# A change to a kernel

A Trainium2 kernel in raw Bass. Each change is traced through the code before it is run; then its result is given, and at the end why.

## The inputs

The reference program's inputs, by name, type and shape:

~~~text
x: float32 [8, 256, 256]
ctx_1024: float32 [8, 256, 256]
mask_BxSxS2_ik0: int32 [8, 256, 256]
L0_xattn_Wq: float32 [256, 256]
L0_xattn_Wk: float32 [256, 256]
L0_xattn_Wv: float32 [256, 256]
L0_xattn_bv: float32 [256]
L0_xattn_Wo: float32 [256, 256]
L0_xattn_bo: float32 [256]
L0_ffn_weight: float32 [256, 256]
L1_xattn_Wq: float32 [256, 256]
L1_xattn_bq: float32 [256]
L1_xattn_Wk: float32 [256, 256]
L1_xattn_bk: float32 [256]
L1_xattn_Wv: float32 [256, 256]
L1_xattn_bv: float32 [256]
L1_xattn_Wo: float32 [256, 256]
L1_xattn_bo: float32 [256]
L1_ffn_gate_w: float32 [16, 256]
L1_ffn_w_gate: float32 [16, 256, 128]
L1_ffn_w_up: float32 [16, 256, 128]
L1_ffn_w_down: float32 [16, 128, 256]
L1_ffn_ws_gate: float32 [256, 256]
L1_ffn_ws_up: float32 [256, 256]
L1_ffn_ws_down: float32 [256, 256]
L2_xattn_Wq: float32 [256, 256]
L2_xattn_bq: float32 [256]
L2_xattn_Wk: float32 [256, 256]
L2_xattn_bk: float32 [256]
L2_xattn_Wv: float32 [256, 256]
L2_xattn_bv: float32 [256]
L2_xattn_qn_scale: float32 [256]
L2_xattn_qn_bias: float32 [256]
L2_xattn_kn_scale: float32 [256]
L2_xattn_kn_bias: float32 [256]
L2_xattn_vn_scale: float32 [256]
L2_xattn_vn_bias: float32 [256]
L2_xattn_Wo: float32 [256, 256]
L2_xattn_bo: float32 [256]
L2_ffn_w_gate: float32 [1024, 256]
L2_ffn_w_up: float32 [1024, 256]
L2_ffn_w_down: float32 [256, 1024]
L3_ffn_qweights: int32 [6, 256, 256]
L3_ffn_scales: float32 [6, 256, 16]
L3_ffn_biases: float32 [6, 256]
L3_ffn_lora_a: float32 [6, 32, 256]
L3_ffn_lora_b: float32 [6, 256, 32]
L3_ffn_ln_gamma: float32 [3, 256]
L3_ffn_ln_beta: float32 [3, 256]
~~~

## The kernel

This version passes the check below. Parts that the changes do not touch are left out, as marked.

~~~python
from contextlib import ExitStack
import concourse.bass as bass
from concourse import mybir
F32 = mybir.dt.float32
BF16 = mybir.dt.bfloat16
I32 = mybir.dt.int32
ALU = mybir.AluOpType
ACT = mybir.ActivationFunctionType
AX = mybir.AxisListType
P = 128
B, S, D = 8, 256, 256
KT = D // P
H, DH = 16, 16
NB = 2
STEPS = B // NB
TOK = NB * S
NT = TOK // P
# ... lines 18 to 23 stand in the diff
GROUP = 16
NBLK = 3
HG = 4
HPG = H // HG
# ... lines 28 to 31 left out
KROWS = NSPLIT * DH
KALL = KROWS + 2
NEG = -1e30
SCALE = DH ** -0.5
ROUND = 1.5 * 2.0 ** 23
LN_EPS = 1e-5
L2_EPS = 1e-6
CLIP = 1e-5
Q_MAX = 127.0
W_L0Q, W_L0K, W_L0V, W_L0F, W_L1Q, W_L1K, W_L1V, W_L2Q, W_L2K, W_L2V = range(10)
W_QKV = ((W_L0Q, W_L0K, W_L0V), (W_L1Q, W_L1K, W_L1V), (W_L2Q, W_L2K, W_L2V))
(V_L0BV, V_L0BO, V_L1BV, V_L1BO, V_L2BQ, V_L2BK, V_L2BV, V_L2VS, V_L2VB, V_L2BO, V_L3B) = range(11)
V_BV = (V_L0BV, V_L1BV)
V_BO = (V_L0BO, V_L1BO, V_L2BO)
N_VEC = V_L3B + 6
# ... lines 47 to 51 left out
    def step(self, key):
        self.order.setdefault(key, len(self.order))
        return self.sem, self.unit
    def at(self, i, key):
        if self.known is None:
            return self.sem, 1
        done = self.unit * (self.known[key] + 1) + self.head
        return self.sem, done if i is None else i * (self.unit * len(self.known)) + done
# ... lines 60 to 62 left out
def build(nc, known, x_d, ctx_t_d, ctx_d, mask_d, mask_t_d, w_d, wo_d, vec_d, col_d, gate_d,
          expert_d, wq_gate_d, wq_up_d, wq_down_d, w3_d, scale3_d, la_d, lb_d, out_d):
    made = {}
    with ExitStack() as ctx:
        def sb(name, shape, dt=F32):
            return ctx.enter_context(nc.sbuf_tensor(name, shape, dt))
# ... lines 69 to 74 left out
        vec = sb("vec", [P, N_VEC, D])
        col = sb("col", [P, N_COL, KT])
        gate_w = sb("gate_w", [P, KT, E])
        expert = sb("expert", [P, RING, 3 * D])
# ... lines 79 to 89 left out
        ctx_t = sb("ctx_t", [P, NB, KT, S])
# ... lines 91 to 100 left out
        probs = sb("probs", [P, 2 * HPG, SJ * S])
# ... lines 102 to 126 left out
        held = sb("held", [P, 1])
        wsum = sb("wsum", [P, 3])
# ... lines 129 to 136 stand in the diff
        y_tok, v_tok = [[work[:, s, n, :].rearrange("p (a d) -> p a d", a=SJ) for s in range(NB)] for n in range(2)]
        o_tok = y_tok
        y_t = o_t = [work[:, s, 1, :].rearrange("p (k t) -> p k t", k=KT) for s in range(NB)]
        h_tok = ctx_n
        xq = [parts[:, 0, s, :, :] for s in range(NB)]
        xq_t = [parts[:, 1, s, :, :] for s in range(NB)]
        raw_w = [probs[:, 0:4, :].rearrange("p a t -> p (a t)"), probs[:, 4:8, :].rearrange("p a t -> p (a t)"),
                 work[:, :, :, :].rearrange("p a b t -> p (a b t)")]
        scale3 = k_st[:, :, :, :, :].bitcast(F32).rearrange("p s h m t -> p (s h m t)")[:, 0:KT * 6 * D].rearrange(
            "p (k n o) -> p k n o", k=KT, n=6)
        lora = q_st[:, :, :, :, :].bitcast(F32).rearrange("p s h m t -> p (s h m t)")
        la = lora[0:R_LORA, 0:6 * D].rearrange("r (n d) -> r n d", n=6)
        lb = lora[0:R_LORA, 6 * D:12 * D].rearrange("r (n d) -> r n d", n=6)
# ... lines 150 to 158 left out
        turn = {use: 0 for use in banks}
# ... lines 160 to 180 left out
        def wait_drained(eng, i, key):
            eng.wait_ge(*drained[bank_of[key]].at(i, key))
# ... lines 183 to 207 left out
        ln_done = per_stream("ln_done")
        tok_made = signal("tok_made")
# ... lines 210 to 214 left out
        v_ready = per_stream("v_ready")
# ... lines 216 to 222 left out
        silu_done = signal("silu_done")
# ... lines 224 to 229 left out
        A, B = range(NB)
        def attention(part, L, s):
            part.maxima(L, s, 0)
            yield 0
            part.rows(L, s, 0)
# ... lines 235 to 255 stand in the diff
            part.output(L, s, 1)
            yield 8
            part.values(L, s, 3)
            part.output(L, s, 2)
            yield 9
            part.output(L, s, 3)
        def beside_next(part, gap, L, s):
            if gap == 0:
                part.project_in(L, s)
# ... lines 265 to 282 stand in the diff
                part.project_in(2, s)
# ... lines 284 to 296 stand in the diff
            elif gap == 7:
                part.down(s * SJ)
            elif gap == 8:
                part.down(s * SJ + 1)
                part.ln("l3a", s)
            elif gap == 9:
                part.turn("l3a", s)
                part.q(3, s)
        def opening(part):
            part.load(A)
            part.ln("l0a", A)
            part.kv(0, A)
            part.turn("l0a", A)
            part.q(0, A)
# ... lines 311 to 323 stand in the diff
                beside_next(part, gap, 0, A)
            for gap in attention(part, 1, A):
                beside_next(part, gap, 0, B)
            for e in range(RING):
                part.expert(e)
            for gap in attention(part, 1, B):
                if gap == 0:
# ... lines 331 to 353 stand in the diff
                    part.q_turn(B)
            for gap in attention(part, 2, B):
                beside_quantised(part, gap, A)
# ... lines 357 to 426 stand in the diff
        def diag_kind(L, j):
            return 2 if L == 1 else (1 if j == 0 else 0)
# ... lines 429 to 433 left out
            return (what, L, s)
        def split_bias(what, m):
# ... lines 436 to 442 stand in the diff
            pe.wait_ge(*const_ready.at(None, "last"))
            pe.wait_ge(*abs_sum.at(None, 2))
            mm(ps[:, 0, 0:3], ones[:, :], wsum[:, :], start=True, stop=True).then_inc(*sum_all.step("all"))
            pe.wait_ge(*load["la"].at(None, 0))
            pe.wait_ge(*load["lb"].at(None, 0))
            for n in range(2 * NBLK):
# ... lines 449 to 451 left out
                for kt in range(KT):
                    last = mm(ps[:, bank, kt * D:(kt + 1) * D], la[:, n, kt * P:(kt + 1) * P], lb[:, n, :],
# ... lines 454 to 466 left out
            def token_out(key, weight, act_t):
                t = claim(pe, i, key)
                for a in range(SJ):
                    for kt in range(KT):
                        last = mm(t[:, a * D:(a + 1) * D], act_t[:, kt, a * P:(a + 1) * P], weight[:, kt, :],
                                  start=kt == 0, stop=kt == KT - 1)
                last.then_inc(*tile_filled(key))
# ... lines 474 to 498 left out
            def turn_max(L, s, hg):
                wait_drained(pe, i, ("m", L, s, hg, HPG - 1))
                t = claim(pe, i, ("t", L, s, hg), "m")
                nc.tensor.transpose(t[0:HPG * SJ, 0:P], neg_max[:, hg, :], ident[:, :]).then_inc(
# ... lines 503 to 521 left out
            def values_of(L, s, hg):
                if hg == 0:
                    if L < 2:
                        wait_drained(pe, i, ("v", L, s))
                    else:
                        pe.wait_ge(*v_ready[s].at(i, (L, s, SJ - 1)))
                t = claim(pe, i, ("o", L, s, hg), "o")
                wait_all_drained(pe, i, [("s", L, s, hg, h4) for h4 in range(HPG)])
# ... lines 530 to 543 left out
            class Part:
                def load(s):
                    pass
                masks = store = route = others = ln = quantise = expert = project_add = ffn0_add = lambda *_: None
                def kv(L, s):
                    if L == 3:
                        return
                    if L == 0:
                        pe.wait_ge(*ctx_in[s].at(i, 0))
                    if L < 2:
# ... lines 554 to 560 stand in the diff
                def turn(p, s):
                    pe.wait_ge(*ln_done[s].at(i, (p, s, SJ - 1)))
                    turn_tokens(("xt", p, s), (h_tok if p == "l3f" else xn)[:, mine(s), :])
                def q(L, s):
# ... lines 565 to 567 left out
                    if L < 2:
                        feature_out(("q", L, s), W_QKV[L][0], xn_t[:, s, :, :])
                    else:
                        token_out(("q", L, s), w[:, W_L2Q, :, :], xn_t[:, s, :, :])
                def q_turn(s):
                    pe.wait_ge(*ln_done[s].at(i, ("q", s, SJ - 1)))
                    turn_tokens(("qt", 2, s), y_tok[s])
# ... lines 575 to 582 left out
                def rows(L, s, hg):
                    turn_max(L, s, hg)
                def scores(L, s, hg):
                    for h4 in range(HPG):
                        score(L, s, hg, h4)
                def values(L, s, hg):
# ... lines 589 to 591 left out
                def project_in(L, s):
                    if L == 3:
                        return
                    wait_drained(pe, i, ("ot", L, s, HG - 1))
                    turn_tokens(("op", L, s), o_tok[s])
                def project_out(L, s):
                    pe.wait_ge(*load["wo"].at(None, 0))
                    wait_drained(pe, i, ("op", L, s))
                    token_out(("wo", L, s), wo[:, L, :, :], o_t[s])
                def ffn0(s):
                    wait_drained(pe, i, ("xt", "l0f", s))
                    token_out(("f0", s), w[:, W_L0F, :, :], xn_t[:, s, :, :])
                def logits(s):
                    wait_drained(pe, i, ("xt", "l1f", s))
                    pe.wait_ge(*load["gate"].at(None, 0))
                    t = claim(pe, i, ("logit", s))
                    for a in range(SJ):
                        for kt in range(KT):
                            last = mm(t[:, a * E:(a + 1) * E], xn_t[:, s, kt, a * P:(a + 1) * P], gate_w[:, kt, :],
                                      start=kt == 0, stop=kt == KT - 1)
                    last.then_inc(*tile_filled(("logit", s)))
                def moe():
                    moe_order(Part)
                def up(e, s):
                    wait_drained(pe, i, ("xt", "l1f", s))
                    pe.wait_ge(*expert_in[e % RING].at(i, e))
                    t = claim(pe, i, ("eu", e, s), "up")
                    for n in range(2):
                        for kt in range(KT):
                            c0 = n * D + kt * INNER_E
                            last = mm(t[:, n * S:(n + 1) * S], expert[:, e % RING, c0:c0 + INNER_E], xn_t[:, s, kt, :],
                                      start=kt == 0, stop=kt == KT - 1)
                    last.then_inc(*tile_filled(("eu", e, s)))
                def expert_down(e, s):
# ... lines 626 to 632 stand in the diff
                    pe.wait_ge(*xq_ready.at(i, (s, SJ - 1)))
                    t = claim(pe, i, ("xq", s)).bitcast(BF16)
# ... lines 635 to 639 left out
                def hidden(T):
                    s, a = divmod(T, SJ)
                    wait_drained(pe, i, ("xq", s))
                    for c in range(2):
                        for name, weight in (("hg", wq_gate), ("hu", wq_up)):
                            t = claim(pe, i, (name, T, c))
                            for kt in range(KT):
                                last = mm(t, xq_t[s][:, kt, a * P:(a + 1) * P], weight[:, kt, c * 512:(c + 1) * 512],
                                          start=kt == 0, stop=kt == KT - 1)
                            last.then_inc(*tile_filled((name, T, c)))
                def down(T):
# ... lines 651 to 657 left out
                    for k in range(INNER // P):
                        last = mm(t[:, 0:D], hid_t[T][:, k, :], wq_down[:, k, :], start=k == 0, stop=k == INNER // P - 1)
                    last.then_inc(*tile_filled(("hd", T)))
                def block_in(n, s):
                    if n:
                        wait_drained(pe, i, ("z", n - 1, s))
# ... lines 664 to 672 stand in the diff
            with pe.Fori(0, STEPS) as step:
                i = step
# ... lines 675 to 678 left out
        def _(act):
# ... lines 680 to 685 left out
            def split_hi(what, L, s):
# ... lines 687 to 691 left out
                if key is None:
                    nc.scalar.activation(hi, ctx_t[:, s, :, :], ACT.Copy).then_inc(*part_hi[s].step((what, L, s)))
# ... lines 694 to 717 left out
            class Part:
                def load(s):
                    pass
                def kv(L, s):
                    if L == 2:
                        return
                    if L == 0:
                        act.wait_ge(*ctx_in[s].at(i, 0))
                    split_hi("k", L, s)
                def kv_turn(s):
                    split_hi("k", 2, s)
                def turn(p, s):
# ... lines 730 to 734 left out
                def q_turn(s):
                    split_hi("q", 2, s)
                def scores(L, s, hg):
                    exps(L, s, hg)
                def values(L, s, hg):
# ... lines 740 to 742 left out
                def project_in(L, s):
                    if L < 3:
                        drain(("op", L, s), o_t[s])
                def logits(s):
                    pass
                def route(s):
                    act.wait_ge(*route.at(i, ("shift", s)))
                    nc.scalar.activation(logit[:, mine(s), :], logit[:, mine(s), :], ACT.Exp).then_inc(*route_exp.step(s))
# ... lines 751 to 759 stand in the diff
                    wait_filled(act, i, ("xq", s))
                    nc.scalar.activation(xq_t[s], tile_of(("xq", s)).bitcast(BF16)[:, 0:KT * S].rearrange(
                        "p (k t) -> p k t", t=S), ACT.Copy).then_inc(*tile_drained(("xq", s)))
                def hidden(T):
# ... lines 764 to 768 left out
                def down(T):
                    wait_filled(act, i, ("ht", T))
                    nc.scalar.activation(hid_t[T], tile_of(("ht", T)).bitcast(BF16).rearrange(
                        "p (k t) -> p k t", k=INNER // P), ACT.Copy).then_inc(*tile_drained(("ht", T)))
# ... lines 773 to 785 stand in the diff
                i = step
# ... lines 787 to 790 left out
        def _(dve):
            V = nc.vector
            for n, name in enumerate(("wq_gate", "wq_up", "wq_down")):
                dve.wait_ge(*load[name].at(None, 0))
                V.tensor_reduce(wsum[:, n:n + 1], raw_w[n], AX.X, ALU.add, apply_absolute_value=True).then_inc(*abs_sum.step(n))
            dve.wait_ge(*sum_all.at(None, "all"))
            V.tensor_scalar(w_unit[:, :], ps[:, 0, 0:3], 1.0 / (D * INNER), CLIP, ALU.mult, ALU.max).then_inc(*prep.step("unit"))
# ... lines 798 to 801 left out
            for n in range(3):
                V.tensor_scalar(raw_w[n], raw_w[n], w_scale[:, n:n + 1], ROUND, ALU.mult, ALU.add).then_inc(*prep.step(("round", n)))
# ... lines 804 to 817 left out
            for n in range(2 * NBLK):
                V.tensor_scalar(w3[:, n, :, :], w3[:, n, :, :].bitcast(I32), 1.0 / 7.5, -1.0, ALU.mult, ALU.add).then_inc(
                    *prep.step(("deq", n)))
            for n in range(2 * NBLK):
                dve.wait_ge(*prep.at(None, ("deq", n)))
                V.tensor_tensor(w3[:, n, :, :], w3[:, n, :, :], scale3[:, :, n, :], ALU.mult).then_inc(*prep.step(("mul", n)))
            for n in range(2 * NBLK):
                dve.wait_ge(*prep.at(None, ("mul", n)))
                dve.wait_ge(*lora_done.at(None, n))
                V.tensor_tensor(w3[:, n, :, :], ps[:, 1 + n % 4, :].rearrange("p (k o) -> p k o", k=KT), w3[:, n, :, :],
                                ALU.add).then_inc(*lora_used.step(n))
# ... lines 829 to 834 left out
            dve.wait_ge(*load["vec"].at(None, 0))
# ... lines 836 to 838 left out
            def spread(n, many):
                return vec[:, n, :].unsqueeze(1).to_broadcast([P, many, D])
            def layer_norm(key, s, src, dst, eps, heads_last=False):
                for a in range(SJ):
                    V.bn_stats(bn[:, s * SJ + a, :], src[:, a, :]).then_inc(*ln_stats[s].step((key, s, a)))
                dve.wait_ge(*ln_stats[s].at(i, (key, s, SJ - 1)))
                hold()
                for a in range(SJ):
                    V.bn_aggr(mv[:, s * SJ + a, :], bn[:, s * SJ + a, :]).then_inc(*ln_moments[s].step((key, s, a)))
                dve.wait_ge(*ln_moments[s].at(i, (key, s, SJ - 1)))
                V.tensor_scalar(var_eps[:, mine(s)], mv[:, mine(s), 1], eps, None, ALU.add).then_inc(*ln_var[s].step((key, s)))
                dve.wait_ge(*ln_rstd[s].at(i, (key, s)))
                for a in range(SJ):
                    T = s * SJ + a
                    out, inp = dst[:, a, :], src[:, a, :]
                    if heads_last:
                        out = out.rearrange("p (m d h) -> p h m d", m=2, d=DH)
                        inp = inp.rearrange("p (h m d) -> p h m d", m=2, d=DH)
                    V.tensor_scalar(out, inp, mv[:, T, 0:1], rstd[:, T:T + 1], ALU.subtract, ALU.mult).then_inc(
                        *ln_done[s].step((key, s, a)))
            def with_bias(key, n_vec, dst):
                wait_filled(dve, i, key)
                V.tensor_tensor(dst, tile_of(key).rearrange("p (a d) -> p a d", a=SJ),
                                spread(n_vec, SJ), ALU.add).then_inc(*tile_drained(key))
                wait_drained(dve, i, key)
            def split_rest(what, L, s):
# ... lines 865 to 867 left out
                if L == 2 or key is None:
                    V.tensor_tensor(rest, rest if L == 2 else ctx_t[:, s, :, :], hi, ALU.subtract).then_inc(
# ... lines 870 to 881 left out
            def add(key, s, out=x, base=x):
                wait_filled(dve, i, key)
                V.tensor_tensor(out[:, mine(s), :], tile_of(key).rearrange("p (a d) -> p a d", a=SJ), base[:, mine(s), :],
                                ALU.add).then_inc(*tile_drained(key))
# ... lines 886 to 917 left out
            def normalise(L, s, hg):
# ... lines 919 to 922 left out
                V.reciprocal(inv, t[:, :, :, DH]).then_inc(*inverted.step((L, s, hg)))
                dve.wait_ge(*inverted.at(i, (L, s, hg)))
                out = o_tok[s][:, :, hg * HPG * DH:(hg + 1) * HPG * DH].rearrange("p a (h d) -> p a h d", d=DH)
                V.tensor_tensor(out, t[:, :, :, 0:DH], inv.unsqueeze(3).to_broadcast([P, SJ, HPG, DH]), ALU.mult).then_inc(
# ... lines 927 to 929 left out
            class Part:
                def load(s):
                    pass
                def masks():
                    dve.wait_ge(*mask_in.at(i, 1))
                    for n, out in enumerate((mask_s, mask_t)):
                        V.tensor_scalar(out[:, :, :, :].rearrange("p b j t -> p (b j t)"), mask_int[n], 0, NEG,
                                        ALU.is_equal, ALU.mult).then_inc(*mask_ready.step(n))
                def kv(L, s):
                    if L < 2:
                        split_rest("k", L, s)
                        wait_filled(dve, i, ("v", L, s))
                        for a in range(SJ):
                            done = V.tensor_tensor(
                                v[:, s * SJ + a, :, 0:DH],
                                tile_of(("v", L, s))[:, a * D:(a + 1) * D].rearrange("p (h d) -> p h d", d=DH),
                                vec[:, V_BV[L], :].rearrange("p (h d) -> p h d", d=DH), ALU.add)
                        done.then_inc(*tile_drained(("v", L, s)))
# ... lines 948 to 962 stand in the diff
                        dve.wait_ge(*pv_done.at(i, (L - 1, s, HG - 1)))
# ... lines 964 to 969 stand in the diff
                    wait_x(p, s)
                    layer_norm(p, s, x[:, mine(s), :], (h_tok if p == "l3f" else xn)[:, mine(s), :], LN_EPS,
                               heads_last=p == "l3a")
                def q(L, s):
                    if L == 2:
                        with_bias(("q", L, s), V_L2BQ, y_tok[s])
                        layer_norm("q", s, y_tok[s], y_tok[s], L2_EPS)
                    else:
                        split_rest("q", L, s)
                def q_turn(s):
                    split_rest("q", 2, s)
                def maxima(L, s, hg):
                    reduce_maxima(L, s, hg)
                def rows(L, s, hg):
                    max_rows(L, s, hg)
                def output(L, s, hg):
                    normalise(L, s, hg)
                    if L == 3 and hg == HG - 1:
                        V.tensor_tensor(x[:, mine(s), :], x[:, mine(s), :], o_tok[s], ALU.add).then_inc(
                            *o_ready.step(s))
                def project_add(L, s):
                    dve.wait_ge(*x_bias[s].at(i, (L, s)))
                    add(("wo", L, s), s)
                def ffn0_add(s):
                    add(("f0", s), s)
                def logits(s):
                    pass
                def route(s):
# ... lines 998 to 1007 left out
                    V.tensor_reduce(lsum[:, sl], logit[:, sl, :], AX.X, ALU.add).then_inc(*route.step(("sum", s)))
# ... lines 1009 to 1011 left out
                    V.tensor_tensor(score[:, sl, 0:E], logit[:, sl, :], lsum[:, sl].unsqueeze(2).to_broadcast([P, SJ, E]),
                                    ALU.mult).then_inc(*route.step(("score", s)))
# ... lines 1014 to 1025 left out
                    V.scalar_tensor_tensor(combine[:, sl, :], marked[:, sl, 0:E], 1.5, score[:, sl, 0:E], ALU.is_ge,
                                           ALU.mult).then_inc(*route.step(("combine", s)))
                    dve.wait_ge(*route.at(i, ("combine", s)))
# ... lines 1029 to 1035 stand in the diff
                def expert_down(e, s):
                    wait_filled(dve, i, ("ed", e, s))
                    if e == 0:
                        dve.wait_ge(*ln_done[s].at(i, ("l1f", s, SJ - 1)))
                    else:
                        wait_drained(dve, i, ("ed", e - 1, s))
                    for a in range(SJ):
                        T = s * SJ + a
                        part = tile_of(("ed", e, s))[:, a * D:(a + 1) * D]
                        if e < E:
                            done = V.scalar_tensor_tensor(x[:, T, :], part, combine[:, T, e:e + 1], x[:, T, :],
                                                          ALU.mult, ALU.add)
                        else:
                            done = V.tensor_tensor(x[:, T, :], part, x[:, T, :], ALU.add)
                    done.then_inc(*tile_drained(("ed", e, s)))
                def quantise(s):
                    sl = mine(s)
                    dve.wait_ge(*ln_done[s].at(i, ("l2f", s, SJ - 1)))
                    V.tensor_reduce(amax[:, sl], xn[:, sl, :], AX.X, ALU.max, apply_absolute_value=True).then_inc(*quant.step(("amax", s)))
                    dve.wait_ge(*quant.at(i, ("amax", s)))
                    V.tensor_scalar(amax[:, sl], amax[:, sl], CLIP, 1.0 / Q_MAX, ALU.max, ALU.mult).then_inc(*quant.step(("clip", s)))
                    dve.wait_ge(*quant.at(i, ("clip", s)))
                    V.reciprocal(qscale[:, sl], amax[:, sl]).then_inc(*quant.step(("scale", s)))
                    V.tensor_scalar(dq_up[:, sl], amax[:, sl], w_unit[:, 1:2], None, ALU.mult).then_inc(*quant.step(("dq_up", s)))
                    V.tensor_scalar(dq_gate[:, sl], amax[:, sl], w_unit[:, 0:1], None, ALU.mult).then_inc(*quant.step(("dq_gate", s)))
                    dve.wait_ge(*quant.at(i, ("dq_gate", s)))
                    for a in range(SJ):
                        T = s * SJ + a
                        V.tensor_scalar(xn[:, T, :], xn[:, T, :], qscale[:, T:T + 1], ROUND, ALU.mult, ALU.add).then_inc(
# ... lines 1065 to 1071 left out
                def hidden(T):
                    h = hid[T]
                    for c in range(2):
# ... lines 1075 to 1077 left out
                        V.scalar_tensor_tensor(cs, tile_of(("hu", T, c)), dq_up[:, T:T + 1], cs, ALU.mult, ALU.mult).then_inc(
# ... lines 1079 to 1083 left out
                    V.tensor_scalar(hm, hm, CLIP, 1.0 / Q_MAX, ALU.max, ALU.mult).then_inc(*quant.step(("hclip", T)))
                    dve.wait_ge(*quant.at(i, ("hclip", T)))
                    V.reciprocal(hscale[:, T:T + 1], hm).then_inc(*quant.step(("hscale", T)))
                    V.tensor_scalar(dq_down[:, T:T + 1], hm, w_unit[:, 2:3], None, ALU.mult).then_inc(*quant.step(("dqd", T)))
                    dve.wait_ge(*quant.at(i, ("dqd", T)))
                    V.tensor_scalar(h, h, hscale[:, T:T + 1], ROUND, ALU.mult, ALU.add).then_inc(*quant.step(("hround", T)))
                    dve.wait_ge(*quant.at(i, ("hround", T)))
                    V.tensor_scalar(hid_q[:, T, :], h, ROUND, Q_MAX, ALU.subtract, ALU.min).then_inc(*hid_ready.step(T))
                def down(T):
                    wait_filled(dve, i, ("hd", T))
                    V.scalar_tensor_tensor(x[:, T, :], tile_of(("hd", T))[:, 0:D], dq_down[:, T:T + 1], x[:, T, :],
                                           ALU.mult, ALU.add).then_inc(*tile_drained(("hd", T)))
                def block_in(n, s):
                    with_bias(("y", n, s), V_L3B + 2 * n, y_tok[s])
                    layer_norm(("y", n), s, y_tok[s], xn[:, mine(s), :], LN_EPS)
                def block_out(n, s):
                    dve.wait_ge(*x_bias[s].at(i, ("f3", n, s)))
# ... lines 1101 to 1107 stand in the diff
                layers(Part)
                for ahead in closing(Part):
                    i = step + 1 if ahead else step
        @block.gpsimd
        def _(pool):
# ... lines 1113 to 1115 left out
            def select(key, after, out, pattern, base, mult, op, fill):
                pool.wait_ge(*const_ready.at(None, after))
                G.affine_select(out=out, in_=out, compare_op=op, fill=fill, base=base, pattern=pattern,
                                channel_multiplier=mult).then_inc(*const_ready.step(key))
# ... lines 1120 to 1132 left out
            clear("last", v[:, :, :, DH:DH + 1], 1.0)
# ... lines 1134 to 1136 left out
            pool.wait_ge(*load["vec"].at(None, 0))
            i = 0
            def power(key, s):
                pool.wait_ge(*ln_var[s].at(i, (key, s)))
                G.tensor_tensor(rstd[:, mine(s)], var_eps[:, mine(s)], neg_half[:, mine(s)], ALU.pow).then_inc(*ln_rstd[s].step((key, s)))
# ... lines 1142 to 1144 left out
                    *part_lo[s].step((what, L, s)))
            class Part:
# ... lines 1147 to 1155 stand in the diff
                    power(p, s)
                    if p in ("l0a", "l1a", "l2a"):
                        L = int(p[1])
                        pool.wait_ge(*ln_done[s].at(i, (p, s, SJ - 1)))
                        G.tensor_tensor(x[:, mine(s), :], x[:, mine(s), :], vec[:, V_BO[L], :].unsqueeze(1).to_broadcast([P, SJ, D]),
                                        ALU.add).then_inc(*x_bias[s].step((L, s)))
                def q(L, s):
                    if L == 2:
                        power("q", s)
                    else:
                        split_low("q", L, s)
                def q_turn(s):
                    split_low("q", 2, s)
                def moe():
                    moe_order(Part)
                def block_in(n, s):
                    wait_drained(pool, i, ("h", n, s) if n else ("xt", "l3f", s))
                    G.tensor_tensor(h_tok[:, mine(s), :], h_tok[:, mine(s), :],
                                    vec[:, V_L3B + 2 * n + 1, :].unsqueeze(1).to_broadcast([P, SJ, D]),
                                    ALU.add).then_inc(*x_bias[s].step(("f3", n, s)))
                    power(("y", n), s)
                    if n == NBLK - 1:
                        pool.wait_ge(*x_bias[s].at(i, ("f3", n, s)))
# ... lines 1179 to 1185 stand in the diff
                layers(Part)
                for ahead in closing(Part):
                    i = step + 1 if ahead else step
        @block.sync
        def _(sp):
# ... lines 1191 to 1196 left out
            for kt in range(KT):
                sp.dma_start(scale3[:, kt, :, :].rearrange("p n o -> p (n o)"),
                             scale3_d[kt].unsqueeze(1).to_broadcast([P // GROUP, GROUP, 6 * D])).then_inc(*load["scale3"].step(kt))
            sp.dma_start(vec[:, :, :], vec_d.unsqueeze(0).to_broadcast([P, N_VEC, D])).then_inc(*load["vec"].step(0))
# ... lines 1201 to 1217 left out
            def load_expert(e):
                sp.dma_start(expert[:, e % RING, :], expert_d[:, e, :]).then_inc(*expert_in[e % RING].step(e))
# ... lines 1220 to 1224 left out
            class Part:
                def load(s):
                    sp.wait_ge(*stored[s].before(i))
                    sp.dma_start(ctx_t[:, s, :, :].rearrange("p k t -> p (k t)"), ctx_t_d[i, s]).then_inc(*ctx_in[s].step(0))
                    sp.dma_start(x[:, mine(s), :], x_d[i, :, mine(s), :]).then_inc(*x_in[s].step(0))
                def others():
# ... lines 1231 to 1234 left out
                def expert(e):
                    load_expert(e)
                def kv(L, s):
                    if L != 2:
                        stack("k", L, s, k_st, SPLIT_K)
                def kv_turn(s):
                    stack("k", 2, s, k_st, SPLIT_K)
# ... lines 1242 to 1244 left out
                def q_turn(s):
                    stack("q", 2, s, q_st, SPLIT_Q)
                def rows(L, s, hg):
                    load_max(L, s, hg)
                def moe():
                    moe_order(Part)
                def expert_down(e, s):
                    if s == NB - 1 and e + RING < ES:
                        wait_filled(sp, i, ("ed", e, s))
                        load_expert(e + RING)
                def store(s):
# ... lines 1256 to 1262 stand in the diff
                layers(Part)
                for ahead in closing(Part):
# ... lines 1265 to 1267 left out
    return {n: s.order for n, s in made.items()}
def heads_inside(a, axis):
    import numpy as np
    shape = a.shape
    a = a.reshape(*shape[:axis], H // 2, 2, DH, *shape[axis + 1:])
    return np.ascontiguousarray(np.moveaxis(a, axis, axis + 2)).reshape(shape)
def lay_out(t):
    import numpy as np
    t = {n: np.asarray(a) for n, a in t.items()}
    def rows(a):
        return a.reshape(-1, P, a.shape[1]).transpose(1, 0, 2).reshape(P, -1)
# ... lines 1279 to 1287 left out
    for pre, turn in (("L0", True), ("L1", True), ("L2", False)):
# ... lines 1289 to 1295 left out
    vec = np.stack([t["L0_xattn_bv"], t["L0_xattn_bo"], t["L1_xattn_bv"], t["L1_xattn_bo"], perm(t["L2_xattn_bq"]),
# ... lines 1297 to 1305 left out
    down = np.concatenate([t["L1_ffn_w_down"], t["L1_ffn_ws_down"].reshape(2, INNER_E, D)]).transpose(1, 0, 2)
    expert = np.concatenate([experts("gate"), experts("up"), down], axis=2)
# ... lines 1308 to 1310 left out
    ctx_t = heads_inside(ctx, 2).reshape(STEPS, NB, S, KT, P).transpose(0, 1, 4, 3, 2).reshape(STEPS, NB, P, -1)
# ... lines 1312 to 1328 left out
    for _ in range(2):
# ... lines 1330 to 1337 left out
~~~

## The check

Each version is built for the chip and then run in the instruction-level simulator with its race detector on. The run must end, and the outputs must be finite and agree with the reference within bounds. A version can fail by a data race, a semaphore race, a deadlock, NaN or inf, wrong values, a read of memory that it has not written, or a refusal by the build. The simulator fills memory that was never written with NaN and refuses most reads of bytes that still belong to an earlier tile.

## Change 1, to the kernel above

~~~diff
--- before.py
+++ after.py
@@ -18,6 +18,7 @@
 SJ = S // P
 E, TOP_K, INNER_E = 16, 2, 128
 ES = E + 2
+AHEAD = 4
 RING = 6
 INNER = 1024
 R_LORA = 32
@@ -129,8 +130,8 @@
         w_unit = sb("w_unit", [P, 3])
         w_scale = sb("w_scale", [P, 3])
         mask_int = [hid_q[:, 2 * n:2 * n + 2, :].bitcast(I32).rearrange("p a t -> p (a t)") for n in range(2)]
-        silu_g = [probs[:, n // 2, (n % 2) * S:(n % 2 + 1) * S] for n in range(4)]
-        act_e = [probs[:, 2 + n // 2, (n % 2) * S:(n % 2 + 1) * S] for n in range(4)]
+        silu_g = [probs[:, n // 2, (n % 2) * S:(n % 2 + 1) * S] for n in range(AHEAD * NB)]
+        act_e = [probs[:, HPG + n // 2, (n % 2) * S:(n % 2 + 1) * S] for n in range(AHEAD * NB)]
         hid = expert[:, :, :].rearrange("p r c -> p (r c)")
         hid = [hid[:, T * INNER:(T + 1) * INNER] for T in range(NT)]
         hid_t = [work[:, T // SJ, T % SJ, :].bitcast(BF16).rearrange("p (k t) -> p k t", k=INNER // P) for T in range(NT)]
@@ -235,21 +236,21 @@
             part.maxima(L, s, 1)
             yield 1
             part.scores(L, s, 0)
+            part.rows(L, s, 1)
             yield 2
-            part.rows(L, s, 1)
             part.maxima(L, s, 2)
             yield 3
             part.scores(L, s, 1)
+            part.rows(L, s, 2)
             part.values(L, s, 0)
             yield 4
-            part.rows(L, s, 2)
             part.maxima(L, s, 3)
             yield 5
             part.scores(L, s, 2)
+            part.rows(L, s, 3)
+            yield 6
             part.values(L, s, 1)
             part.output(L, s, 0)
-            yield 6
-            part.rows(L, s, 3)
             yield 7
             part.scores(L, s, 3)
             part.values(L, s, 2)
@@ -265,18 +266,19 @@
             elif gap == 1:
                 part.kv(L + 1, s)
                 part.project_out(L, s)
+            elif gap == 3:
                 part.project_add(L, s)
                 part.ln("l0f", s)
-            elif gap == 3:
+            elif gap == 4:
                 part.turn("l0f", s)
-            elif gap == 4:
+            elif gap == 5:
                 part.ffn0(s)
-            elif gap == 5:
+            elif gap == 6:
                 part.ffn0_add(s)
                 part.ln("l1a", s)
-            elif gap == 6:
+            elif gap == 7:
                 part.turn("l1a", s)
-            elif gap == 7:
+            elif gap == 8:
                 part.q(L + 1, s)
         def beside_quantised(part, gap, s):
             if gap == 0:
@@ -284,13 +286,13 @@
             elif gap == 1:
                 part.kv(3, s)
                 part.project_out(2, s)
+            elif gap == 2:
                 part.project_add(2, s)
                 part.ln("l2f", s)
             elif gap == 3:
                 part.quantise(s)
             elif gap == 4:
                 part.quantised(s)
-            elif gap == 5:
                 part.hidden(s * SJ)
             elif gap == 6:
                 part.hidden(s * SJ + 1)
@@ -311,13 +313,13 @@
         def layers(part):
             part.load(B)
             for gap in attention(part, 0, A):
-                if gap == 0:
-                    part.ln("l0a", B)
-                elif gap == 1:
+                if gap == 1:
                     part.kv(0, B)
                 elif gap == 3:
+                    part.ln("l0a", B)
+                elif gap == 4:
                     part.turn("l0a", B)
-                elif gap == 5:
+                elif gap == 6:
                     part.q(0, B)
             part.others()
             for gap in attention(part, 0, B):
@@ -331,23 +333,17 @@
                     part.project_in(1, A)
                 elif gap == 1:
                     part.project_out(1, A)
+                elif gap == 3:
                     part.project_add(1, A)
                     part.ln("l1f", A)
-                elif gap == 3:
+                elif gap == 4:
                     part.turn("l1f", A)
+                elif gap == 5:
+                    part.logits(A)
+                elif gap == 6:
                     part.masks()
-                elif gap == 4:
-                    part.logits(A)
-                elif gap == 5:
+                elif gap == 7:
                     part.route(A)
-                elif gap == 6:
-                    part.kv(2, A)
-                elif gap == 9:
-                    part.kv_turn(A)
-            part.project_in(1, B)
-            part.project_out(1, B)
-            part.project_add(1, B)
-            part.ln("l1f", B)
             part.moe()
             for gap in attention(part, 2, A):
                 if gap == 3:
@@ -357,70 +353,96 @@
             for gap in attention(part, 3, A):
                 beside_quantised(part, gap, B)
             for gap in attention(part, 3, B):
-                if gap == 0:
+                if gap == 1:
                     part.ln("l3f", A)
-                elif gap == 1:
+                elif gap == 2:
                     part.turn("l3f", A)
-                elif gap == 2:
+                elif gap == 3:
                     part.block_in(0, A)
                 elif gap == 4:
+                    part.block_turn(0, A)
+                elif gap == 5:
                     part.block_out(0, A)
                 elif gap == 6:
                     part.block_in(1, A)
+                elif gap == 7:
+                    part.block_turn(1, A)
                 elif gap == 8:
                     part.block_out(1, A)
+                elif gap == 9:
+                    part.block_in(2, A)
         def closing(part):
             yield 0
             part.ln("l3f", B)
-            part.block_in(2, A)
+            part.block_turn(2, A)
             part.turn("l3f", B)
             part.block_out(2, A)
             part.block_in(0, B)
             part.store(A)
-            part.block_out(0, B)
             yield 1
             part.load(A)
             yield 0
+            part.block_turn(0, B)
+            part.block_out(0, B)
             part.block_in(1, B)
+            yield 1
+            part.kv(0, A)
+            yield 0
+            part.block_turn(1, B)
             part.block_out(1, B)
             yield 1
             part.ln("l0a", A)
-            part.kv(0, A)
             yield 0
             part.block_in(2, B)
             yield 1
             part.turn("l0a", A)
             part.q(0, A)
             yield 0
+            part.block_turn(2, B)
             part.block_out(2, B)
             part.store(B)
         def moe_order(part):
-            lead = 3
+            lead = 4
             items = [(e, A) for e in range(lead)]
             for e in range(ES):
                 items += [(e, B)] + ([(e + lead, A)] if e + lead < ES else [])
             part.up(*items[0])
+            part.project_in(1, B)
+            part.up(*items[1])
             for n, item in enumerate(items):
                 left = len(items) - 1 - n
-                if n == 2:
+                if n == 0:
+                    part.project_out(1, B)
+                    part.project_add(1, B)
+                    part.ln("l1f", B)
+                elif n == 2:
                     part.turn("l1f", B)
                 elif n == 3:
                     part.logits(B)
                     part.route(B)
-                elif n == 9:
+                elif n == 8:
+                    part.kv(2, A)
+                elif n == 11:
+                    part.kv_value(A)
+                elif n == 13:
+                    part.kv_turn(A)
+                elif n == 16:
                     part.kv(2, B)
-                elif n == 12:
+                elif n == 19:
+                    part.kv_value(B)
+                elif n == 21:
                     part.kv_turn(B)
-                if n + 1 < len(items):
-                    part.up(*items[n + 1])
+                if n + 2 < len(items):
+                    part.up(*items[n + 2])
                 part.expert_down(*item)
                 if left == lead:
                     part.ln("l2a", A)
                 elif left == lead - 1:
                     part.turn("l2a", A)
                     part.q(2, A)
+                elif left == lead - 3:
+                    part.q_turn(A)
             part.ln("l2a", B)
-            part.q_turn(A)
             part.turn("l2a", B)
             part.q(2, B)
         CAUSAL = (True, True, False, False)
@@ -436,7 +458,7 @@
             c = C_L1BQ if what == "q" else C_L1BK
             return col[:, c, m:m + 1]
         def item_no(e, s):
-            return e * NB + s
+            return e % AHEAD * NB + s
         @block.tensor
         def _(pe):
             mm = nc.tensor.matmul
@@ -554,7 +576,10 @@
                         feature_out(("k", L, s), W_QKV[L][1], ctx_t[:, s, :, :])
                     else:
                         token_out(("k", L, s), w[:, W_L2K, :, :], ctx_t[:, s, :, :])
-                    token_out(("v", L, s), w[:, W_QKV[L][2], :, :], ctx_t[:, s, :, :])
+                    if L < 2:
+                        token_out(("v", L, s), w[:, W_QKV[L][2], :, :], ctx_t[:, s, :, :])
+                def kv_value(s):
+                    token_out(("v", 2, s), w[:, W_L2V, :, :], ctx_t[:, s, :, :])
                 def kv_turn(s):
                     pe.wait_ge(*ln_done[s].at(i, ("k", s, SJ - 1)))
                     turn_tokens(("kt", 2, s), y_tok[s])
@@ -626,7 +651,7 @@
                     wait_drained(pe, i, ("eu", e, s))
                     t = claim(pe, i, ("ed", e, s), "down")
                     for a in range(SJ):
-                        last = mm(t[:, a * D:(a + 1) * D], act_e[item_no(e, s) % 4][:, a * P:(a + 1) * P],
+                        last = mm(t[:, a * D:(a + 1) * D], act_e[item_no(e, s)][:, a * P:(a + 1) * P],
                                   expert[:, e % RING, 2 * D:3 * D], start=True, stop=True)
                     last.then_inc(*tile_filled(("ed", e, s)))
                 def quantised(s):
@@ -664,9 +689,10 @@
                         turn_tokens(("h", n, s), h_tok[:, mine(s), :])
                     wait_drained(pe, i, ("h", n, s) if n else ("xt", "l3f", s))
                     token_out(("y", n, s), w3[:, 2 * n, :, :], xn_t[:, s, :, :])
-                def block_out(n, s):
+                def block_turn(n, s):
                     pe.wait_ge(*ln_done[s].at(i, (("y", n), s, SJ - 1)))
                     turn_tokens(("yt", n, s), xn[:, mine(s), :])
+                def block_out(n, s):
                     wait_drained(pe, i, ("yt", n, s))
                     token_out(("z", n, s), w3[:, 2 * n + 1, :, :], y_t[s])
             opening(Part)
@@ -751,9 +777,9 @@
                 def moe():
                     moe_order(Part)
                 def up(e, s):
-                    n = item_no(e, s) % 4
-                    if (e - 2) >= 0:
-                        wait_drained(act, i, ("eu", e - 2, s))
+                    n = item_no(e, s)
+                    if e >= AHEAD:
+                        wait_drained(act, i, ("eu", e - AHEAD, s))
                     wait_filled(act, i, ("eu", e, s))
                     nc.scalar.activation(silu_g[n], tile_of(("eu", e, s))[:, 0:S], ACT.Silu).then_inc(*silu_done.step((e, s)))
                 def quantised(s):
@@ -773,13 +799,14 @@
                 def block_in(n, s):
                     if n:
                         drain(("h", n, s), xn_t[:, s, :, :])
-                def block_out(n, s):
+                def block_turn(n, s):
                     wait_filled(act, i, ("yt", n, s))
                     for kt in range(KT):
                         done = nc.scalar.activation(y_t[s][:, kt, :], tile_of(("yt", n, s))[:, kt * S:(kt + 1) * S], ACT.Gelu,
                                                     scale=col[:, C_G + n, kt:kt + 1], bias=col[:, C_BETA + n, kt:kt + 1])
                     done.then_inc(*tile_drained(("yt", n, s)))
                 masks = others = ln = quantise = expert = maxima = rows = output = project_out = lambda *_: None
+                kv_value = block_out = lambda *_: None
                 project_add = ffn0 = ffn0_add = expert_down = store = lambda *_: None
             opening(Part)
             with act.Fori(0, STEPS) as step:
@@ -948,15 +975,6 @@
                     elif L == 2:
                         with_bias(("k", L, s), V_L2BK, y_tok[s])
                         layer_norm("k", s, y_tok[s], y_tok[s], L2_EPS)
-                        with_bias(("v", L, s), V_L2BV, v_tok[s])
-                        layer_norm("v", s, v_tok[s], v_tok[s], L2_EPS)
-                        dve.wait_ge(*ln_done[s].at(i, ("v", s, SJ - 1)))
-                        V.tensor_tensor(v_tok[s], v_tok[s], spread(V_L2VS, SJ), ALU.mult).then_inc(*tok_made.step(s))
-                        dve.wait_ge(*tok_made.at(i, s))
-                        for a in range(SJ):
-                            V.tensor_tensor(v[:, s * SJ + a, :, 0:DH], v_tok[s][:, a, :].rearrange("p (h d) -> p h d", d=DH),
-                                            vec[:, V_L2VB, :].rearrange("p (h d) -> p h d", d=DH), ALU.add).then_inc(
-                                *v_ready[s].step((L, s, a)))
                     else:
                         split_rest("k", L, s)
                         dve.wait_ge(*ctxn_in[s].at(i, 0))
@@ -964,6 +982,16 @@
                         for a in range(SJ):
                             V.tensor_copy(v[:, s * SJ + a, :, 0:DH], ctx_n[:, s * SJ + a, :].rearrange(
                                 "p (h d) -> p h d", d=DH)).then_inc(*v_ready[s].step((L, s, a)))
+                def kv_value(s):
+                    with_bias(("v", 2, s), V_L2BV, v_tok[s])
+                    layer_norm("v", s, v_tok[s], v_tok[s], L2_EPS)
+                    dve.wait_ge(*ln_done[s].at(i, ("v", s, SJ - 1)))
+                    V.tensor_tensor(v_tok[s], v_tok[s], spread(V_L2VS, SJ), ALU.mult).then_inc(*tok_made.step(s))
+                    dve.wait_ge(*tok_made.at(i, s))
+                    for a in range(SJ):
+                        V.tensor_tensor(v[:, s * SJ + a, :, 0:DH], v_tok[s][:, a, :].rearrange("p (h d) -> p h d", d=DH),
+                                        vec[:, V_L2VB, :].rearrange("p (h d) -> p h d", d=DH), ALU.add).then_inc(
+                            *v_ready[s].step((2, s, a)))
                 def kv_turn(s):
                     split_rest("k", 2, s)
                 def ln(p, s):
@@ -1029,7 +1057,7 @@
                 def moe():
                     moe_order(Part)
                 def up(e, s):
-                    n = item_no(e, s) % 4
+                    n = item_no(e, s)
                     dve.wait_ge(*silu_done.at(i, (e, s)))
                     V.tensor_tensor(act_e[n], tile_of(("eu", e, s))[:, S:2 * S], silu_g[n], ALU.mult).then_inc(
                         *tile_drained(("eu", e, s)))
@@ -1101,7 +1129,7 @@
                     if n == NBLK - 1:
                         dve.wait_ge(*x_bias[s].at(i, ("out", s)))
                     add(("z", n, s), s, x if n == NBLK - 1 else h_tok, h_tok)
-                store = others = turn = quantised = expert = scores = values = project_in = project_out = ffn0 = lambda *_: None
+                store = others = turn = quantised = expert = scores = values = project_in = project_out = ffn0 = block_turn = lambda *_: None
             opening(Part)
             with dve.Fori(0, STEPS) as step:
                 i = step
@@ -1147,9 +1175,10 @@
                 def kv(L, s):
                     if L == 2:
                         power("k", s)
-                        power("v", s)
                     else:
                         split_low("k", L, s)
+                def kv_value(s):
+                    power("v", s)
                 def kv_turn(s):
                     split_low("k", 2, s)
                 def ln(p, s):
@@ -1179,7 +1208,7 @@
                         G.tensor_tensor(h_tok[:, mine(s), :], h_tok[:, mine(s), :], x[:, mine(s), :], ALU.add).then_inc(
                             *x_bias[s].step(("out", s)))
                 load = others = expert = turn = masks = maxima = rows = scores = values = output = project_in = project_out = project_add = ffn0 = ffn0_add = logits = route = lambda *_: None
-                up = expert_down = quantise = quantised = hidden = down = block_out = store = lambda *_: None
+                up = expert_down = quantise = quantised = hidden = down = block_turn = block_out = store = lambda *_: None
             opening(Part)
             with pool.Fori(0, STEPS) as step:
                 i = step
@@ -1256,7 +1285,7 @@
                     wait_drained(sp, i, ("z", NBLK - 1, s))
                     sp.dma_start(out_d[i, :, mine(s), :], x[:, mine(s), :]).then_inc(*stored[s].step(0))
                 masks = ln = turn = maxima = scores = values = output = project_in = project_out = project_add = ffn0 = ffn0_add = logits = route = lambda *_: None
-                up = quantise = quantised = hidden = down = block_in = block_out = lambda *_: None
+                up = quantise = quantised = hidden = down = kv_value = block_in = block_turn = block_out = lambda *_: None
             opening(Part)
             with sp.Fori(0, STEPS) as step:
                 i = step
~~~

### Trace

1. The hunks in order.
   - `AHEAD = 4` is new.
   - `silu_g` and `act_e` go to 8 entries, in `probs` rows 0-3 and `HPG + n // 2`.
   - `attention`: `rows` 1, 2 and 3 move earlier, and `values(1)`/`output(0)` move past yield 6.
   - `beside_next` and `beside_quantised`: parts move to other gaps.
   - `layers`: layer 0 of B, layer 1 of A, and the kv(2,A) and layer-1 B tail go elsewhere. The l3f/block parts shift, with `block_turn` split out.
   - `closing`: `kv(0, A)` now comes before `ln("l0a", A)`.
   - `moe_order`: lead 4, ups two ahead, new places for kv/kv_value/kv_turn/q_turn.
   - `item_no` becomes `e % AHEAD * NB + s`.
   - PE: `kv_value` and `block_turn` are split out.
   - ACT: the wait distance is AHEAD.
   - DVE, Pool and SP: matching methods or lambdas.

2. Bounds of the new slots. `probs` is `[P, 2 * HPG, SJ * S]` = [128, 8, 512]. With n = 0..7, `silu_g` uses rows 0..3 and `act_e` rows 4..7, columns 0:256 or 256:512. The largest `item_no` is 3*2+1 = 7. All slots are in bounds and disjoint, and no SBUF is added.

3. Item list: 0..3 = (0..3,A), 4=(0,B), 5=(4,A), 6=(1,B), 7=(5,A), ..., 12=(4,B), ..., 31=(17,A), 32..35=(14..17,B). The total is 4 + 18 + 14 = 36. After the two first ups, `up(items[n + 2])` runs for n up to 33, so each item is raised once.

4. Is a silu slot overwritten early? (4,A) reuses slot 0 of (0,A). ACT has `if e >= AHEAD: wait_drained(act, i, ("eu", e - AHEAD, s))`, and DVE attaches that drain to the multiply that reads `silu_g[n]`. Closed for every e from 4 to 17.

5. Is an `act_e` slot overwritten while PE reads it? DVE writes slot 0 for (4,A) in up at n=3. DVE passed `expert_down(0,A)` at n=0, with `wait_filled(dve, i, ("ed", e, s))`. Middle: (8,A) is item 13, raised at n=11, and its predecessor (4,A) is item 5. B: (4,B) is item 12, raised at n=10, and (0,B) went down at n=4. Last: (17,B) is item 35, raised at n=33, and (13,B) is item 30. The down always comes first.

6. Do the wider slots collide with attention probabilities on entry? The lower or upper half may still be read by PE in `values(1,B,2)` or `values(1,B,3)`. ACT writes `silu_g` only after `wait_filled(act, i, ("eu", e, s))`, and DVE waits on `silu_done`. The eu matmuls are issued after all values of attention(1,B). The Trainium skill's TensorE page says matmuls start and complete in program order. So those reads are over.

7. And on exit? Layer 2's exps write both halves. Every PE down waits `("eu", e, s)` drained, so DVE has finished with silu and act slots before the final down. The score matmuls follow the downs on PE, and exps need the score tile. The exps body is left out, but it consumes that tile. Closed by `wait_drained(pe, i, ("eu", e, s))`.

8. Expert ring, RING=6. SP loads e+6 at `expert_down(e,B)`, item 2e+4, after `wait_filled`. PE's ups of e and the A down of e are earlier on PE. The first need for expert e+6 is `up(e+6,A)`, item 2e+9, raised at n=2e+7, later than n=2e+4. For e=0 that is item 9, n=7, and the load is issued at n=4. Experts 4 and 5 are preloaded. No circular wait.

9. Can two ups ahead deadlock over banks? PE order: up(n+1), ed(n-1), up(n+2), ed(n). DVE order is the same. Even with one "up" bank, up(n+2) needs only eu(n+1) drained, which DVE does before ed(n-1). The bank table is left out, but the cycle does not form for one or more banks. ACT's silu precedes DVE's read of the same bank through `silu_done`, so those two do not collide.

10. Is B ready in time? `turn("l1f", B)` is at n=2, just before `up(items[4])` = (0,B) in the same trip. `project_add` and `ln` are at n=0. `logits` and `route` are at n=3, and `expert_down(0,B)` at n=4 reads `combine`. For A, `route(A)` ends in attention(1,B) gap 7, before the first down. Closed.

11. Moved kv(2,A). `y_tok[A]` is `o_tok[A]`, read by project_in(1,A) in attention(1,B) gap 0. `v_tok[A]` is `o_t[A]`, read by project_out(1,A). DVE consumed the wo tile in project_add at gap 3. At n=8 and n=11 both areas are free. For B, project_in and project_out come at the start and at n=0, against n=16 and n=19. `v[:, s]` was last read by layer-1 values. V's writers still step `v_ready` with `(2, s, a)`, the key that `values_of` waits for.

12. k to q in `y_tok[A]`: kv_turn(A) at n=13 makes DVE wait for the kt tile in `split_rest`, whose wait is in left-out lines. q(2,A) comes at left 3, n=32. The kt transposes precede q's matmul on PE, and `with_bias` waits for that matmul. q_turn(A) at n=34 follows q.

13. Is `ln("l2a", A)` after A's last down? left==4 is n=31, item (17,A), and the call follows `expert_down`. `turn("l2a", A)` at n=32 rewrites `xn_t[A]`, whose last up was issued at n=29, earlier on PE. Closed.

14. Attention order. maxima(hg) precedes rows(hg) for 1, 2 and 3. values(0) precedes scores(2), and values(1) precedes scores(3), so the two halves of `probs` are still freed. project_add at gap 3 leaves the wo tile undrained across PE's scores(0), rows(1), maxima(2); the "t" and "o" claims name the uses "m" and "o" and the m and s ones are left out, so no printed line makes them wait on that tile.

15. Semaphore key order across steps. The opening has ln then kv, and the closing's ahead part now has kv then ln. Do they share a counter? kv(0) steps the part signals, `stacked["k"]` and the k and v tiles. ln steps `ln_stats`, `ln_moments`, `ln_var`, `ln_rstd`, `ln_done` and `x_bias`. None is common, and kv, turn, q keep their relative order. The same holds for kv(0,B) before ln(l0a,B). How bank counters treat ahead keys among B's keys is left out. kv(0,A) stays after block_in(1,B) and before block_in(2,B), but passes B's yt and z tiles of block 1. That is the one order that the printed lines cannot fully settle.

16. Data of kv(0,A) ahead: it follows load(A), and PE has `ctx_in[s].at(i, 0)` under ahead's i. `v[A]` and `k_st[A]` were last used in attention(3,A). Closed.

17. block_in(2,A) at gap 9: it needs z(1,A) drained, which block_out(1,A) does at gap 8. `block_turn` waits `ln_done` of y, and `block_out` waits yt drained. Each block has in, turn, out in that order in both streams.

18. Names: `kv_value` and `block_turn` exist on PE, ACT, DVE, Pool and SP, by def or lambda. PE's kv returns for L==3 and issues v for L<2 only, while v of L=2 is called once per stream. No method is missing.

19. Weighing: no fault found. The riskiest new access is DVE's `act_e[n]` write two items ahead, closed by `wait_filled(dve, i, ("ed", e, s))` of expert e-4. The remaining doubt is the left-out bank bookkeeping around the moved kv(0,A). The forecast is a pass.

Verdict before the run: it passes the check (chance of passing: 83 in 100).

### Result

The version passed the check.

## Why change 1 passed

A near version failed with a data race:

~~~text
RaceCondition: Single-core race (core 0)
WRITE(probs) without proper synchronization with prior op READ(probs) which is PE instruction #834, but this WRITE is only synchronized with PE instructions through #833.
Prior Instruction I-1641 :  PE Matmult wait:S[drained4]>=R[PE_tmp_1638] out=[dt.float32@ps_set+2048:[[4096, 128], [1, 256]]] in=[dt.float32@expert_set+512:[[4608, 128], [1, 256]], dt.float32@probs_set+1024:[[4096, 128], [1, 128]]] start_tensor_calc=True stop_tensor_calc=True tile_size=(128, 128) tile_position=(0, 0) 
[cut]
~~~

From that version to this one:

~~~diff
--- before.py
+++ after.py
@@ -19,4 +19,5 @@
 E, TOP_K, INNER_E = 16, 2, 128
 ES = E + 2
+AHEAD = 4
 RING = 6
 INNER = 1024
@@ -130,6 +131,6 @@
         w_scale = sb("w_scale", [P, 3])
         mask_int = [hid_q[:, 2 * n:2 * n + 2, :].bitcast(I32).rearrange("p a t -> p (a t)") for n in range(2)]
-        silu_g = [probs[:, n // 2, (n % 2) * S:(n % 2 + 1) * S] for n in range(4)]
-        act_e = [probs[:, 2 + n // 2, (n % 2) * S:(n % 2 + 1) * S] for n in range(4)]
+        silu_g = [probs[:, n // 2, (n % 2) * S:(n % 2 + 1) * S] for n in range(AHEAD * NB)]
+        act_e = [probs[:, HPG + n // 2, (n % 2) * S:(n % 2 + 1) * S] for n in range(AHEAD * NB)]
         hid = expert[:, :, :].rearrange("p r c -> p (r c)")
         hid = [hid[:, T * INNER:(T + 1) * INNER] for T in range(NT)]
@@ -458,5 +459,5 @@
             return col[:, c, m:m + 1]
         def item_no(e, s):
-            return e * NB + s
+            return e % AHEAD * NB + s
         @block.tensor
         def _(pe):
@@ -651,5 +652,5 @@
                     t = claim(pe, i, ("ed", e, s), "down")
                     for a in range(SJ):
-                        last = mm(t[:, a * D:(a + 1) * D], act_e[item_no(e, s) % 4][:, a * P:(a + 1) * P],
+                        last = mm(t[:, a * D:(a + 1) * D], act_e[item_no(e, s)][:, a * P:(a + 1) * P],
                                   expert[:, e % RING, 2 * D:3 * D], start=True, stop=True)
                     last.then_inc(*tile_filled(("ed", e, s)))
@@ -777,7 +778,7 @@
                     moe_order(Part)
                 def up(e, s):
-                    n = item_no(e, s) % 4
-                    if (e - 2) >= 0:
-                        wait_drained(act, i, ("eu", e - 2, s))
+                    n = item_no(e, s)
+                    if e >= AHEAD:
+                        wait_drained(act, i, ("eu", e - AHEAD, s))
                     wait_filled(act, i, ("eu", e, s))
                     nc.scalar.activation(silu_g[n], tile_of(("eu", e, s))[:, 0:S], ACT.Silu).then_inc(*silu_done.step((e, s)))
@@ -1057,5 +1058,5 @@
                     moe_order(Part)
                 def up(e, s):
-                    n = item_no(e, s) % 4
+                    n = item_no(e, s)
                     dve.wait_ge(*silu_done.at(i, (e, s)))
                     V.tensor_tensor(act_e[n], tile_of(("eu", e, s))[:, S:2 * S], silu_g[n], ALU.mult).then_inc(
~~~

The riskiest place is DVE's `act_e` write, because `up` now runs two items ahead of `expert_down`. A slot returns after `e % AHEAD * NB + s`, so (4,A) reuses the slot of (0,A). (4,A) is item 5, raised in trip 3, while DVE passed `wait_filled(dve, i, ("ed", e, s))` for (0,A) in trip 0. B's (4,B) is item 12, raised in trip 10, after the down of (0,B) in trip 4.

The near version kept four slots through `item_no(e, s) % 4`, so (2,A) reused the slot of (0,A). In trip 0, `up(items[2])` comes before `expert_down(items[0])`. PE therefore issues the up matmuls of (2,A) and then the down of (0,A), and DVE's write waits only for the former. That fits "only synchronized with PE instructions through #833" against a read in #834. The read is at `probs_set+1024`, row 2 column 0, the near version's `act_e[0]`. `expert_set+512` is ring slot 0's down weight. The writer is cut, so the pair (0,A)/(2,A) is likely. ACT's eu wait guards `silu_g` and says nothing about PE's `act_e` read.

The rule, from the code and the message: a slot may be rewritten only after a wait that covers its last PE read.

The trace in hindsight. The forecast was right. Step 5 decided it: it found each predecessor's down ahead of the slot's next write, and items 5, 12, 13, 30 and 35 recount correctly, as do the trips. Step 4 correctly covers the silu half. Steps 7, 9, 12, 14 and 15 lean on left-out lines: the exps body, the bank table, the wait in `split_rest`, the m and s claims, and the counters for keys taken ahead. The pass settles those doubts for the simulator; on a chip they are not run.

To carry over. When a pipeline issues producers further ahead of consumers, recount the buffer slots: the slot's previous read must be waited for before the next write in the writer's own order, and a wait on a different reader does not cover it unless that reader is a later compute instruction on the same engine as that read, or had itself waited for that read.
